# A change to a kernel

A Trainium2 kernel in raw Bass. Each change is traced through the code before it is run; then its result is given, and at the end why.

## The inputs

From the reference program:

~~~python
kernel_name = 'mk_hybrid_d1_jaxref_r4_2c368b'
~~~

The reference program's inputs, by name, type and shape:

~~~text
L0_attn_a_x: float32 [1, 2048, 512]
L0_attn_a_Wq: float32 [512, 512]
L0_attn_a_Wk: float32 [512, 512]
L0_attn_a_Wv: float32 [512, 512]
L0_attn_a_Wo: float32 [512, 512]
L0_attn_b_Wq: float32 [512, 2048]
L0_attn_b_Wk: float32 [512, 2048]
L0_attn_b_Wv: float32 [512, 2048]
L0_attn_b_conv_q_w: float32 [2048, 4]
L0_attn_b_conv_q_b: float32 [2048]
L0_attn_b_conv_k_w: float32 [2048, 4]
L0_attn_b_conv_k_b: float32 [2048]
L0_attn_b_conv_v_w: float32 [2048, 4]
L0_attn_b_conv_v_b: float32 [2048]
L0_attn_b_Wfa: float32 [512, 128]
L0_attn_b_Wfb: float32 [128, 2048]
L0_attn_b_A_log: float32 [16]
L0_attn_b_dt_bias: float32 [2048]
L0_attn_b_Wb: float32 [512, 16]
L0_attn_b_Wga: float32 [512, 128]
L0_attn_b_Wgb: float32 [128, 2048]
L0_attn_b_o_norm_w: float32 [128]
L0_attn_b_Wo: float32 [2048, 512]
L0_ffn_Wg: float32 [512, 8]
L0_ffn_bg: float32 [8]
L0_ffn_Wgate: float32 [6, 512, 256]
L0_ffn_bgate: float32 [6, 256]
L0_ffn_Wup: float32 [6, 512, 256]
L0_ffn_bup: float32 [6, 256]
L0_ffn_Wdown: float32 [6, 256, 512]
L0_ffn_bdown: float32 [6, 512]
L0_ffn_Ws_up: float32 [512, 512]
L0_ffn_bs_up: float32 [512]
L0_ffn_Ws_down: float32 [512, 512]
L0_ffn_bs_down: float32 [512]
~~~

## The kernel

This version passes the check below. Parts that the changes do not touch are left out, as marked.

~~~python
from contextlib import ExitStack, contextmanager
import concourse.bass as bass
from concourse import mybir
F32 = mybir.dt.float32
I32 = mybir.dt.int32
ALU = mybir.AluOpType
ACT = mybir.ActivationFunctionType
AX = mybir.AxisListType
P = 128
T = 2048
D = 512
NT = T // P
KC = D // P
EPS = 1e-5
NR = 6
NE = 8
FH = 256
HC = FH // P
SC = D // P
FT = 512
FN = T // FT
H = 16
HJ = 4
HE = 2
HU = HJ * HE
HG = H // HU
C = 32
TT = 256
TN = T // TT
RB = TT // P
HALO = 3
CH = TT // C
NG = HE * CH
HB = C // 2
LEVELS = 5
KEPS = 1e-6
UNITS = TN * HG
SLOTS = CH
PROJ = 3 * HU
RING = 6
JOB_BANKS = (4, 5, 6, 7)
K_ID, K_ONE, K_JM, K_MASK, K_EPS5, K_EPS6, K_JLT = 0, 128, 256, 260, 452, 453, 454
K_N = 518
D_EYE, D_ROW, D_M0 = 0, 256, 512
D_N = 514
# ... lines 46 to 67 left out
def delta_constants():
    import numpy as np
    c = np.zeros((P, D_N), np.float32)
    p = np.arange(P)
    c[:, D_EYE:D_EYE + HB * HB] = np.eye(HB, dtype=np.float32).reshape(-1)
    for m in range(8):
        c[:, D_ROW + m * C + m] = 1.0
    c[:, D_M0] = p % C < HB
    c[:, D_M0 + 1] = p % C >= HB
    return c
class Order:
    def __init__(self, eng, sem, base=0):
        self.eng, self.sem, self.base, self.n = eng, sem, base, 0
    def done(self, ins):
        ins.then_inc(self.sem, 1)
        self.n += 1
        return self.n
    def wait(self, n=None):
        self.eng.wait_ge(self.sem, self.base + (self.n if n is None else n))
@contextmanager
def stage_semaphores(nc):
    used = []
    def sem(name):
        used.append(nc.alloc_semaphore(name=name))
        return used[-1]
    yield sem
    nc.clear_and_free_semaphores(used)
    nc.all_engine_barrier()
def norm_stage(nc, tag, x_sb, xnt, ps, cst, gram=False, source=None, constants_from=None, ahead=None, store_to=None):
    with ExitStack() as c2:
        sem = c2.enter_context(stage_semaphores(nc))
        sb = lambda n, s: c2.enter_context(nc.sbuf_tensor(tag + n, s, F32))
# ... lines 100 to 103 left out
        xn = sb("xn", [P, 2, D])
        order = sem(tag + "dve_order")
        var_ready = sem(tag + "var_ready")
        std_ready = sem(tag + "std_ready")
# ... lines 108 to 113 left out
        with nc.Block() as block:
# ... lines 115 to 131 left out
            def _(dve):
                o = Order(dve, order)
                for i in range(NT):
                    if source is not None and i % 4 == 0:
# ... lines 136 to 156 left out
            def _(act):
                if constants_from is not None:
                    act.wait_ge(const_in, 16)
                act.wait_ge(var_ready, 1)
                act.activation(rstd[:, :], mv[:, :, 1], ACT.Sqrt, bias=cst[:, K_EPS5:K_EPS5 + 1]).then_inc(std_ready, 1)
                with act.Fori(0, NT // 2, 1) as ii:
                    for b in range(2):
                        i = ii * 2 + b
                        act.wait_ge(xn_read[b], ii + 1)
                        act.activation(xnt[:, :, bass.ds(i * P, P)],
                                       ps[:, b, :].rearrange("p (k t) -> p k t", k=KC), ACT.Copy).then_inc(bank_free[b], 1)
# ... lines 168 to 187 left out
def attention_stage(nc, x_sb, xnt, ps, cst, dram, ahead):
    with ExitStack() as c2:
        sem = c2.enter_context(stage_semaphores(nc))
        sb = lambda n, s: c2.enter_context(nc.sbuf_tensor("at_" + n, s, F32))
# ... lines 192 to 194 left out
        w_in = {n: sem("at_in_" + n) for n in w}
        g_upper, g_turned, g_ready, t1_ps, t1_ready, s_ps, neg_max, exp_ready, p_ready, r1_ps, r1_ready, m_ps, m_ready, order = (
            sem("at_" + n) for n in ("g_upper", "g_turned", "g_ready", "t1_ps", "t1_ready", "s_ps", "neg_max", "exp_ready", "p_ready",
                                     "r1_ps", "r1_ready", "m_ps", "m_ready", "order"))
        y_ps = [sem(f"at_y_ps{b}") for b in range(4)]
        y_read = [sem(f"at_y_read{b}") for b in range(4)]
        with nc.Block() as block:
            @block.sync
            def _(sp):
                for n in ("wk", "wq", "wo", "wvt"):
                    sp.dma_start(w[n][:, :, :], dram[n].rearrange("(k p) n -> p k n", p=P)).then_inc(w_in[n], 16)
                ahead(sp)
            @block.tensor
            def _(pe):
                def product(banks, lhs, rhs, signal):
                    for e in range(KC):
                        for k in range(KC):
                            last = pe.matmul(ps[:, banks + e, :], lhs[:, k, e * P:(e + 1) * P], rhs[:, k, :],
                                             start=(k == 0), stop=(k == KC - 1))
                        last.then_inc(signal, 1)
# ... lines 215 to 262 left out
            def _(dve):
                o = Order(dve, order)
                for e in range(KC):
                    dve.wait_ge(s_ps, e + 1)
# ... lines 267 to 278 left out
def ffn_stage(nc, tag, x_sb, xnt, ps, cst, dram, store_to, wg, wu, wgu_in):
    with ExitStack() as c2:
        sem = c2.enter_context(stage_semaphores(nc))
        sb = lambda n, s: c2.enter_context(nc.sbuf_tensor(tag + n, s, F32))
# ... lines 283 to 301 left out
        cmp_a, cmp_b = (wb[:, 0, 2 * n:2 * n + 2, :].rearrange("p a (b c d) -> p (a b) c d", c=NE, d=NE) for n in range(2))
        names = ("w_in", "wr_in", "wd_in", "wsu_in", "wsd_in", "wt_out", "order", "logits_ps", "logits_max",
                 "exp_ready", "probs_ready", "wt_ps", "wt_ready", "acc_ps", "acc_read", "stored", "gated")
        (w_in, wr_in, wd_in, wsu_in, wsd_in, wt_out, order, logits_ps, logits_max, exp_ready, probs_ready, wt_ps,
         wt_ready, acc_ps, acc_read, stored, gated) = (sem(tag + n) for n in names)
        up_ps, gate_ready, hid_ready, hid_read = ([sem(tag + f"{n}{b}") for b in range(2)]
# ... lines 308 to 310 left out
        NU = len(units)
        ALL = FN * NU
        routed = lambda v: NR * HC * (v // NU) + max(v % NU - SC, 0)
        wt_dram = nc.dram_tensor(tag + "weights_by_expert", [NT, NE, P], F32).ap()
        x_dram = store_to.rearrange("(n p) d -> n p d", p=P)
        with nc.Block() as block:
# ... lines 317 to 328 left out
                def spread(s):
                    if s >= 2:
                        for b in range(2):
                            sp.wait_ge(hid_ready[b], (s - 1) * NU // 2)
                    for n in range(NR):
                        sp.dma_start(wb[:, s % 2, n, :].rearrange("p (i t) -> p i t", t=P),
                                     wt_dram[4 * s:4 * s + 4, n, :].unsqueeze(0).broadcast_to([P, 4, P])).then_inc(wb_in[s % 2][n], 16)
# ... lines 336 to 426 left out
            def _(dve):
                o = Order(dve, order)
                step = lambda ins: (o.done(ins), o.wait())
                dve.wait_ge(wr_in, 32)
# ... lines 431 to 448 left out
                step(dve.reciprocal(sm[:, :], sm[:, :]))
                step(dve.tensor_tensor(pw[:, :, :], pw[:, :, :], sm[:, :].unsqueeze(2).broadcast_to([P, NT, NE]),
                                       ALU.mult))
                dve.memset(pw[:, :, NR:NR + 1], 1.0).then_inc(probs_ready, 1)
                dve.wait_ge(wt_ps, 1)
                dve.tensor_copy(wtp[:, :], ps[:, 3, 0:P]).then_inc(wt_ready, 1)
                for v in range(ALL):
                    s, (n, c) = v // NU, units[v % NU]
                    b = v % 2
                    if n < NR:
                        dve.wait_ge(up_ps[b], v // 2 + 1)
                        dve.wait_ge(gate_ready[b], (routed(v) - b) // 2 + 1)
                        dve.scalar_tensor_tensor(act_g[:, b, :], ps[:, 2 * b + 1, :], bu[:, n * HC + c:n * HC + c + 1],
                                                 act_g[:, b, :], ALU.add, ALU.mult).then_inc(gated, 1)
                        if c == 0:
                            dve.wait_ge(wb_in[s % 2][n], 16 * (s // 2 + 1))
                        dve.wait_ge(gated, routed(v) + 1)
                        dve.wait_ge(hid_read[b], v // 2)
                        dve.tensor_tensor(hid[:, b, :], act_g[:, b, :], wb[:, s % 2, n, :], ALU.mult).then_inc(hid_ready[b], 1)
                    if v % NU == 0 and s > 0 or v == ALL - 1:
                        e = s - 1 if v < ALL - 1 else s
                        for i in range(4):
                            dve.wait_ge(acc_ps, 4 * e + i + 1)
                            dve.tensor_tensor(x_sb[:, e * 4 + i, :], ps[:, 4 + i, :], x_sb[:, e * 4 + i, :],
                                              ALU.add).then_inc(acc_read, 1)
def main_jobs(k, sl):
    if sl in (3, 4):
        jobs = [("rows", k - 1, i, q) for q in (2 * sl - 6, 2 * sl - 5) for i in range(RB)]
    else:
        unit, first = {0: (k + 1, 8), 1: (k + 1, 12), 2: (k + 1, 16), 5: (k + 1, 20), 6: (k + 2, 0), 7: (k + 2, 4)}[sl]
        jobs = [("proj", unit, first + n, 0) for n in range(4)]
    return [(j[:3], j[3]) for j in jobs if 0 <= j[1] < UNITS]
def short_jobs(k, sl, at):
    w, w2, p = k + 1, k + 2, k - 1
    table = {(0, "long"): [("vrow", k, 1)], (0, "inner"): [("vrow", k, 2)], (0, "split"): [("vrow", k, 3)],
             (1, "inner"): [("gate", p, 0), ("gate", p, 1)], (1, "split"): [("gate", p, 2)], (1, "end"): [("gate", p, 3)],
             (2, "long"): [("turn", p, 0), ("turn", p, 1)], (2, "inner"): [("turn", p, 2)], (2, "split"): [("turn", p, 3)],
             (3, "states"): [("level", w, 0)], (3, "long"): [("level", w, 1)], (3, "end"): [("level", w, 2)],
             (4, "states"): [("sums", w, 0)], (4, "long"): [("level", w, 3)], (4, "end"): [("level", w, 4)],
             (5, "long"): [("level", w, 5)],
             (6, "long"): [("krow", w, 0), ("dec", w2, 0)], (6, "inner"): [("krow", w, 1), ("dec", w2, 1)],
             (6, "split"): [("dec", w2, 2)], (6, "end"): [("dec", w2, 3)],
             (7, "states"): [("cross", w, 0)], (7, "long"): [("krow", w, 2)], (7, "inner"): [("krow", w, 3), ("corner", w, 0)],
             (7, "end"): [("vrow", w, 0)]}
    once = {(1, "end"): ("beta", w, 0), (3, "split"): ("ga", w, 0), (4, "split"): ("fa", w2, 0)}.get((sl, at))
    jobs = [once] if once and once[1] % HG == 0 else []
    return [j for j in jobs + table.get((sl, at), []) if 0 <= j[1] < UNITS]
def place_jobs():
    order = []
    for k in range(-2, UNITS + 1):
        for sl in range(SLOTS):
            main = [j for j, _ in main_jobs(k, sl)]
            order += short_jobs(k, sl, "states") + main[0:2] + short_jobs(k, sl, "long") + short_jobs(k, sl, "inner")
            order += main[2:3] + short_jobs(k, sl, "split") + main[3:4] + short_jobs(k, sl, "end")
    last = {job: n for n, job in enumerate(order)}
    ends, used, place = {b: -1 for b in JOB_BANKS}, {b: 0 for b in JOB_BANKS}, {}
    for job in order:
        if job not in place:
            bank = min(JOB_BANKS, key=lambda b: ends[b])
            place[job] = (bank, used[bank])
            used[bank] += 1
            ends[bank] = last[job]
    return place
def delta_stage(nc, x_in, x_out, xnt_dram, ps, cst, d):
    with ExitStack() as c2:
        sem = c2.enter_context(stage_semaphores(nc))
        sb = lambda n, s: c2.enter_context(nc.sbuf_tensor("dl_" + n, s, F32))
        dcs = sb("dconst", [P, D_N])
        xt = sb("xt", [P, 2, KC, HALO + TT])
        xr = sb("xr", [P, RB, D])
        wab = sb("wab", [P, KC, 2 * P + H])
        wfb = sb("wfb", [P, HU * P])
        wgb = sb("wgb", [P, HU * P])
        wo = sb("wo", [P, 2, 2, D])
        wq = sb("wqkv", [P, RING, KC, P])
        par = sb("par", [P, H, 17])
        nega = sb("nega", [P, H])
        onw = sb("onw", [P, 1])
        qkv = sb("qkv", [P, 3, NG, HJ, C])
        dec = sb("dec", [P, NG, HJ, C])
        kq2 = sb("kq", [P, 2, 2, NG, HJ, C])
        kkt2 = sb("kkt", [P, 2, NG, P])
        val2 = sb("val", [P, 2, NG, P])
        amat2 = sb("amat", [P, 2, NG, 2, C])
        zd2 = sb("zd", [P, 2, NG, C])
        state = sb("state", [P, H, P])
        alt = sb("alt", [P, HU, P])
        sdec = sb("sdec", [P, HJ, HE, P])
        tot2 = sb("tot", [P, 2, NG, HJ])
        fa = sb("fa", [P, TT])
# ... lines 539 to 555 left out
        KK, QQ, VV = 0, 1, 2
# ... lines 557 to 577 left out
        KPS, UPS, OPS = 0, 1, 2
# ... lines 579 to 582 left out
        b_dram = nc.dram_tensor("betas", [H, TT], F32).ap()
        names = """const_ready wab_in par_in onw_in dc_in kps r_ready u_ps u_ready s_ps s_read sd_ready o_ps o_read o_squared tapped
            q_silu k_silu v_silu k_square q_square softplus_abs softplus_exp softplus_ln series near_ready softplus_sum decay_ready
            decayed late left early_keys tot_ready roots kap_ready blocks_ready solved halves z_ready ofac_var ofac_std ofac_ready
            scaled beta_out beta_in xt_in wfb_in wgb_in wo_read x_loaded x_stored nega_ready act_order dve_order
            pool_order""".split()
        s = {n: sem("dl_" + n) for n in names}
        full = {b: sem(f"dl_full{b}") for b in JOB_BANKS}
# ... lines 591 to 593 left out
        def wait_full(eng, *job):
            bank, n = place[job]
            eng.wait_ge(full[bank], n + 1)
        def wait_read(eng, *job):
            bank, n = place[job]
            eng.wait_ge(read[bank], n + 1)
        with nc.Block() as block:
            @block.sync
            def _(sp):
                def load_proj(n):
                    u, i = n // PROJ, n % PROJ
                    if n >= RING:
                        wait_full(sp, "proj", (n - RING) // PROJ, (n - RING) % PROJ)
                    sp.dma_start(wq[:, n % RING], d["dw_qkv"][u % HG, i]).then_inc(w_in[n % RING], 16)
                def load_wo(n):
                    if n >= 4 * UNITS:
                        return
                    u, q = (n - 2) // 4, (n - 2) % 4
                    if n >= 2 and q == 3:
                        wait_full(sp, "rows", u, RB - 1)
                    elif n >= 2:
                        sp.wait_ge(s["wo_read"], 3 * u + q + 1)
                    sp.dma_start(wo[:, n % 2], d["dwo"][n % (4 * HG)]).then_inc(wo_in[n % 2], 16)
# ... lines 617 to 630 left out
                for k in range(-2, UNITS + 1):
                    w, w2, p = k + 1, k + 2, k - 1
                    for sl in range(SLOTS):
                        for job, q in main_jobs(k, sl):
# ... lines 635 to 658 left out
                        if sl == 6 and 0 <= p < UNITS and p % HG == HG - 1:
# ... lines 660 to 663 left out
                            if p < UNITS - 1:
                                sp.wait_ge(s["x_stored"], 16 * (i + 1))
                                sp.dma_start(xr[:], x_in[i + 1]).then_inc(s["x_loaded"], 16)
                        if sl == 7 and 0 <= w2 < UNITS - 1:
                            wait_full(sp, "dec", w2, 3)
                            sp.dma_start(wfb[:], d["dwfb"][(w2 + 1) % HG]).then_inc(s["wfb_in"], 16)
                sp.wait_ge(s["x_stored"], 16 * TN)
            @block.gpsimd
            def _(pool):
# ... lines 673 to 678 left out
                def series(u):
                    pool.wait_ge(s["softplus_exp"], u + 1)
                    if u > 0:
                        pool.wait_ge(s["softplus_sum"], u)
                    for n, c in enumerate((1.0 / 3.0, -0.5, 1.0)):
                        if n == 0:
                            pool.tensor_scalar(poly[:, :], all_w, -0.25, c, ALU.mult, ALU.add).then_inc(s["series"], 1)
                        else:
                            pool.wait_ge(s["series"], 6 * u + 2 * n)
                            pool.tensor_scalar(poly[:, :], poly[:, :], c, None, ALU.add).then_inc(s["series"], 1)
                        pool.wait_ge(s["series"], 6 * u + 2 * n + 1)
                        pool.tensor_tensor(poly[:, :], poly[:, :], all_w, ALU.mult).then_inc(s["series"], 1)
                def near_zero(u):
                    if u >= 2:
                        pool.wait_ge(s["o_ps"], SLOTS * (u - 1))
                    pool.tensor_scalar(flat(kq(u)[:, 1]), all_w, 2.0 ** -6, None, ALU.is_lt).then_inc(s["near_ready"], 1)
                def o_scale(u):
                    pool.wait_ge(s["ofac_ready"], u + 1)
                    for n in range(4):
                        gs = slice(CH * (n % HE) + 4 * (n // HE), CH * (n % HE) + 4 * (n // HE) + 4)
                        pool.tensor_tensor(val(u)[:, gs, :], val(u)[:, gs, :], ofac[:, gs].unsqueeze(2).broadcast_to([P, 4, P]),
                                           ALU.mult).then_inc(s["scaled"], 1)
                def decayed(u, a):
                    pool.wait_ge(s["q_silu" if a == QQ else "k_silu"], u + 1)
                    pool.wait_ge(s["decay_ready"], u + 1)
                    pool.tensor_tensor(flat(kq(u)[:, a]), flat(qkv[:, a]), flat(dec[:]), ALU.mult).then_inc(s["decayed"], 1)
# ... lines 705 to 732 left out
                for k in range(-2, UNITS + 1):
                    w, w2, p = k + 1, k + 2, k - 1
                    prep, ahead, post = 0 <= w < UNITS, 0 <= w2 < UNITS, 0 <= p < UNITS
                    if prep:
                        near_zero(w)
# ... lines 738 to 745 left out
                    if ahead:
                        series(w2)
            @block.scalar
            def _(act):
# ... lines 750 to 757 left out
                def decay_state(k, sl):
                    n = SLOTS * k + sl
                    if sl == 0:
                        act.wait_ge(s["tot_ready"], k + 1)
                    if n > 0:
                        act.wait_ge(s["s_read"], n)
                    for e in range(HE):
                        for j in range(HJ):
                            last = act.activation(sdec[:, j, e, :], heads_state(k, sl)[:, HJ * e + j, :], ACT.Copy,
                                                  scale=tot(k)[:, CH * e + sl, j:j + 1])
                    last.then_inc(s["sd_ready"], 1)
                def take_o(u, sl):
                    n = SLOTS * u + sl
                    act.wait_ge(s["o_ps"], n + 1)
                    act.activation(by_half(val(u))[:, :, sl, :], ps[:, OPS, both].rearrange("p (e v) -> p e v", e=HE),
                                   ACT.Copy).then_inc(s["o_read"], 1)
                    act.wait_ge(s["o_read"], n + 1)
                    for e in range(HE):
                        if n >= 1:
                            act.wait_ge(s["o_squared"], HE * (n - 1) + e + 1)
                        act.activation(junk[:, e, :], val(u)[:, CH * e + sl, :], ACT.Square,
                                       accum_out=oss(u)[:, CH * e + sl:CH * e + sl + 1]).then_inc(s["o_squared"], 1)
                def take_u(k, sl):
                    act.wait_ge(s["u_ps"], SLOTS * k + sl + 1)
                    act.activation(ubuf[:, sl % 2], ps[:, UPS, both].rearrange("p (e v) -> p e v", e=HE),
                                   ACT.Copy).then_inc(s["u_ready"], 1)
# ... lines 784 to 799 left out
                def silu(u, a, signal):
                    for n in range(HU):
                        wait_read(act, "proj", u, HU * (1, 0, 2)[a] + n)
                    act.activation(flat(qkv[:, a]), flat(qkv[:, a]), ACT.Silu).then_inc(signal, 1)
                def rows_out(dst, *job):
                    bank = bank_of(*job)
                    wait_full(act, *job)
                    act.activation(by_half(dst)[:, :, 2 * job[2]:2 * job[2] + 2, :],
                                   ps[:, bank, :].rearrange("p (e c v) -> p e c v", e=HE, v=P), ACT.Copy).then_inc(read[bank], 1)
# ... lines 809 to 852 left out
                def inverse_norms(u):
                    f = kap(u).rearrange("p w g -> p (w g)")
                    wait_read(act, "sums", u, 0)
                    act.preload_act_table_set("natural_log_exp_and_others")
                    o.done(act.activation(kap(u).rearrange("p w g -> p g w"), by_block(turned)[:, :, 0:2], ACT.Ln, bias=eps6))
                    o.wait()
                    act.activation(f, f, ACT.Exp, scale=-0.5).then_inc(s["roots"], 1)
                def shorts(k, sl, at):
                    for job in short_jobs(k, sl, at):
                        if job[0] not in ("level", "turn", "sums", "cross", "corner"):
                            short(job)
                def taps(jobs):
                    for job, _ in jobs:
                        if job[0] == "proj":
                            tap(*job[1:])
                for k in range(-2, UNITS + 1):
                    w, w2, p = k + 1, k + 2, k - 1
                    run, prep, ahead, post = 0 <= k < UNITS, 0 <= w < UNITS, 0 <= w2 < UNITS, 0 <= p < UNITS
                    for sl in range(SLOTS):
                        main = main_jobs(k, sl)
                        if run:
                            decay_state(k, sl)
                        if sl == 0 and post:
                            take_o(p, SLOTS - 1)
                        elif sl > 0 and run:
                            take_o(k, sl - 1)
                        if sl == 3 and prep:
                            act.wait_ge(s["k_silu"], w + 1)
                            act.activation(kkt(w).rearrange("p g v -> p (g v)"), flat(qkv[:, KK]),
                                           ACT.Square).then_inc(s["k_square"], 1)
                        if sl == 7 and ahead:
                            for n in range(4):
                                wait_read(act, "dec", w2, n)
                            if post:
                                for i in range(RB):
                                    wait_full(act, "rows", p, i)
                            act.activation(all_w, flat(dec[:]), ACT.Abs).then_inc(s["softplus_abs"], 1)
                        taps(main[0:1])
                        shorts(k, sl, "states")
                        taps(main[1:2])
                        shorts(k, sl, "long")
                        if run:
                            take_u(k, sl)
                        if sl == 0 and prep:
                            act.wait_ge(s["softplus_exp"], w + 1)
                            if w >= 2:
                                act.wait_ge(s["kps"], SLOTS * (w - 1))
                            act.activation(flat(kq(w)[:, 0]), all_w, ACT.Ln, bias=one).then_inc(s["softplus_ln"], 1)
                            silu(w, QQ, s["q_silu"])
                        if sl == 2 and prep:
                            act.wait_ge(s["softplus_sum"], w + 1)
                            act.preload_act_table_set("natural_log_exp_and_others")
                            for n in range(HU):
                                h = head(w, n)
                                last = act.activation(one_head(dec, n), one_head(dec, n), ACT.Exp, scale=nega[:, h:h + 1])
                            last.then_inc(s["decay_ready"], 1)
                        if sl == 3 and prep:
                            act.wait_ge(s["q_silu"], w + 1)
                            if post:
                                wait_full(act, "turn", p, 3)
                            act.activation(val(w).rearrange("p g v -> p (g v)"), flat(qkv[:, QQ]),
                                           ACT.Square).then_inc(s["q_square"], 1)
                        if sl == 4 and prep:
                            inverse_norms(w)
                        if sl == 6 and prep:
                            silu(w, VV, s["v_silu"])
                        if sl == 7 and ahead:
                            act.wait_ge(s["softplus_abs"], w2 + 1)
                            act.preload_act_table_set("natural_log_exp_and_others")
                            act.activation(all_w, all_w, ACT.Exp, scale=-1.0).then_inc(s["softplus_exp"], 1)
                        shorts(k, sl, "inner")
                        taps(main[2:3])
                        shorts(k, sl, "split")
                        if sl == 2 and prep:
                            silu(w, KK, s["k_silu"])
                        taps(main[3:4])
                        shorts(k, sl, "end")
                        if sl == 1 and post:
                            act.wait_ge(s["ofac_var"], p + 1)
                            act.preload_act_table_set("natural_log_exp_and_others")
                            o.done(act.activation(ofac[:, :], ofac[:, :], ACT.Ln, bias=eps5))
                            o.wait()
                            act.activation(ofac[:, :], ofac[:, :], ACT.Exp, scale=-0.5).then_inc(s["ofac_std"], 1)
            @block.vector
            def _(dve):
                o = Order(dve, s["dve_order"])
                step = lambda ins: (o.done(ins), o.wait())
                dve.wait_ge(s["const_ready"], 1)
                dve.wait_ge(s["dc_in"], 16)
                dve.wait_ge(s["par_in"], 16)
                dve.wait_ge(s["onw_in"], 16)
                def residual(k, sl):
                    if sl % 2 == 0:
                        wait_read(dve, "vrow", k, sl // 2)
                    dve.wait_ge(s["kps"], SLOTS * k + sl + 1)
                    for e in range(HE):
                        g = CH * e + sl
                        last = dve.scalar_tensor_tensor(rbuf[:, e, :], ps[:, KPS, mid(e)], nkap(k)[:, g:g + 1], val(k)[:, g, :],
                                                        ALU.mult, ALU.add)
                    last.then_inc(s["r_ready"], 1)
                def add_state(k, sl):
                    n = SLOTS * k + sl
                    dve.wait_ge(s["sd_ready"], n + 1)
                    dve.wait_ge(s["s_ps"], n + 1)
                    dve.tensor_tensor(heads_state(k, sl + 1).rearrange("p (e j) v -> p j e v", e=HE), sdec[:, :, :, :],
                                      ps[:, 0:HJ, 0:HE * P].rearrange("p j (e v) -> p j e v", e=HE),
                                      ALU.add).then_inc(s["s_read"], 1)
                def convolve(u, i):
                    a, n = (QQ, KK, VV)[i // HU], i % HU
                    h, bank = head(u, n), bank_of("proj", u, i)
                    y_ = one_head(qkv[:, a], n)
                    tap_ = lambda dl: dve.scalar_tensor_tensor(y_, chunks(ps[:, bank, HALO - dl:HALO - dl + TT]),
                                                               par[:, h, 4 * a + 3 - dl:4 * a + 4 - dl], y_, ALU.mult, ALU.add)
                    dve.wait_ge(s["tapped"], PROJ * u + i + 1)
                    step(tap_(1))
                    step(tap_(2))
                    tap_(3).then_inc(read[bank], 1)
                def choose(u):
                    ln, mask = flat(kq(u)[:, 0]), flat(kq(u)[:, 1])
                    dve.wait_ge(s["near_ready"], u + 1)
                    dve.wait_ge(s["series"], 6 * u + 6)
                    dve.wait_ge(s["softplus_ln"], u + 1)
                    dve.tensor_copy(waited[:, 0:1], cst[:, K_ONE:K_ONE + 1])
                    step(dve.copy_predicated(ln, mask.bitcast(I32), poly[:, :]))
                    dve.scalar_tensor_tensor(flat(dec[:]), flat(dec[:]), 0.0, flat(kq(u)[:, 0]),
                                             ALU.max, ALU.add).then_inc(s["softplus_sum"], 1)
                def late_tokens(u, lv):
                    m = 1 << (lv - 1)
                    nb = HU * TT // (2 * m)
                    dv = flat(dec[:]).rearrange("p (n r m) -> p n r m", r=2, m=m)
                    late = kq(u).rearrange("p a g j t -> p a (g j t)").rearrange("p a (n r m) -> p a n r m", r=2, m=m)[:, :, :, 1, :]
                    wait_full(dve, "level", u, lv)
                    if lv > 1:
                        dve.wait_ge(s["left"], LEVELS * u + lv - 1)
                    dve.tensor_tensor(late, late, dv[:, :, 0, 0:1].unsqueeze(1).broadcast_to([P, 2, nb, m]),
                                      ALU.mult).then_inc(s["late"], 1)
                    dve.wait_ge(s["late"], LEVELS * u + lv)
                    dve.tensor_tensor(dv[:, :, 0, 0:1], dv[:, :, 0, 0:1], dv[:, :, 1, 0:1], ALU.mult).then_inc(s["left"], 1)
# ... lines 991 to 1007 left out
                def whole_decay(u):
                    dve.wait_ge(s["left"], LEVELS * (u + 1))
                    dve.tensor_copy(tot(u), dec[:, :, :, 0]).then_inc(s["tot_ready"], 1)
                def turn_beta(u):
                    dve.wait_ge(s["beta_in"], 16 * HU * (u // HG + 1))
                    o.done(dve.transpose(bt, bbt[:, u % HG, :]))
                    mark[("bt", u)] = o.n
                def norm_rows(u):
                    bank = bank_of("sums", u, 0)
                    wait_full(dve, "sums", u, 0)
                    dve.transpose(turned[:].rearrange("p g t -> p (g t)"), ps[:, bank, :]).then_inc(read[bank], 1)
                def norm_tables(u):
                    kapk = kap(u)[:, 0, :]
                    o.wait(mark[("bt", u)])
                    dve.wait_ge(s["roots"], u + 1)
                    o.done(dve.tensor_tensor(kb1, kapk, bt[:, 0:NG], ALU.mult))
                    dve.tensor_scalar(nkap(u), kapk, -1.0, None, ALU.mult).then_inc(s["kap_ready"], 1)
                    o.wait()
                    step(dve.tensor_tensor(kbd.rearrange("p (r g) -> p r g", r=2), kb1.unsqueeze(1).broadcast_to([P, 2, NG]),
                                           kapk.unsqueeze(1).broadcast_to([P, 2, NG]), ALU.mult))
                    step(dve.transpose(kbt, kbd))
                    step(dve.tensor_scalar(kbs[:, 0:HB], kbt[:, 0:HB], m0, None, ALU.mult))
                    step(dve.scalar_tensor_tensor(kbs[:, 0:HB], kbt[:, HB:C], m1, kbs[:, 0:HB], ALU.mult, ALU.add))
                def blocks_out(u):
                    wait_read(dve, "level", u, LEVELS)
                    x1 = turned[:].rearrange("p g t -> p (g t)").rearrange("p (t c) -> p t c", c=C)
                    step(dve.transpose(turned[:].rearrange("p g t -> p (g t)"),
                                       amat(u)[:, :, 0, :].rearrange("p g (h t) -> p t h g", h=2)))
                    step(dve.tensor_scalar(nd, x1[:, :, 0:HB], m0, None, ALU.mult))
                    step(dve.scalar_tensor_tensor(nd, x1[:, :, HB:C], m1, nd, ALU.mult, ALU.add))
                    step(dve.tensor_tensor(nd, nd, kbs[:, 0:HB].unsqueeze(2).broadcast_to([P, HB, HB]), ALU.mult))
                    dve.tensor_tensor(y, eye, nd, ALU.subtract).then_inc(s["blocks_ready"], 1)
                def blocks_in(u):
                    yx = turned[:].rearrange("p g t -> p (g t)").rearrange("p (t c) -> p t c", c=C)
                    dve.wait_ge(s["solved"], u + 1)
                    o.done(dve.tensor_scalar(yx[:, :, 0:HB], y, m0, None, ALU.mult))
                    step(dve.tensor_scalar(yx[:, :, HB:C], y, m1, None, ALU.mult))
                    step(dve.transpose(zd(u).rearrange("p g (h t) -> p t h g", h=2),
                                       turned[:].rearrange("p g t -> p (g t)")))
                    dve.transpose(turned[:].rearrange("p g t -> p (g t)"),
                                  zd(u).rearrange("p g t -> p (g t)")).then_inc(s["halves"], 1)
                def cross_out(u):
                    bank = bank_of("cross", u, 0)
                    wait_full(dve, "cross", u, 0)
                    dve.tensor_tensor(xcr[:, :, 0:HB], ps[:, bank, 0:NG * HB].rearrange("p (g t) -> p g t", t=HB),
                                      kbd[:, 0:NG].unsqueeze(2).broadcast_to([P, NG, HB]), ALU.mult).then_inc(read[bank], 1)
                def corner_in(u):
                    bank = bank_of("corner", u, 0)
                    wait_full(dve, "corner", u, 0)
                    dve.tensor_tensor(zd(u)[:, :, HB:C], zd(u)[:, :, HB:C],
                                      ps[:, bank, 0:NG * HB].rearrange("p (g t) -> p g t", t=HB),
                                      ALU.subtract).then_inc(read[bank], 1)
                    wait_read(dve, "corner", u, 0)
                    dve.tensor_tensor(zd(u), zd(u), kb1.unsqueeze(2).broadcast_to([P, NG, C]),
                                      ALU.mult).then_inc(s["z_ready"], 1)
                def o_var(u):
                    kapq = kap(u)[:, 1, :]
                    dve.wait_ge(s["o_squared"], HE * SLOTS * (u + 1))
                    step(dve.tensor_tensor(ofac[:, :], oss(u), kapq, ALU.mult))
                    dve.scalar_tensor_tensor(ofac[:, :], ofac[:, :], 1.0 / (P * P), kapq, ALU.mult,
                                             ALU.mult).then_inc(s["ofac_var"], 1)
                def o_factor(u):
                    dve.wait_ge(s["ofac_std"], u + 1)
                    dve.scalar_tensor_tensor(ofac[:, :], ofac[:, :], float(P) ** -0.5, kap(u)[:, 1, :],
                                             ALU.mult, ALU.mult).then_inc(s["ofac_ready"], 1)
                def gated(u, n):
                    bank = bank_of("turn", u, n)
                    if n == 0:
                        for j in range(4):
                            wait_read(dve, "gate", u, j)
                    wait_full(dve, "turn", u, n)
                    o_ = sg[:, HJ * (n % HE):HJ * (n % HE) + HJ, P * (n // HE):P * (n // HE) + P]
                    dve.scalar_tensor_tensor(o_, ps[:, bank, :].rearrange("p (j t) -> p j t", j=HJ), onw[:, 0:1], o_,
                                             ALU.mult, ALU.mult).then_inc(read[bank], 1)
                def add_rows(u, n):
                    bank = bank_of("rows", u, n)
                    if n == 0 and u % HG == 0:
                        dve.wait_ge(s["x_loaded"], 16 * (u // HG + 1))
                    if u % HG > 0:
                        wait_read(dve, "rows", u - 1, n)
                    wait_full(dve, "rows", u, n)
                    dve.tensor_tensor(xr[:, n, :], ps[:, bank, :], xr[:, n, :], ALU.add).then_inc(read[bank], 1)
                mark = {}
                for k in range(-2, UNITS + 1):
                    w, w2, p = k + 1, k + 2, k - 1
                    run, prep, ahead, post = 0 <= k < UNITS, 0 <= w < UNITS, 0 <= w2 < UNITS, 0 <= p < UNITS
                    done_before = {0: [(w, 7), (w, 8), (w, 9)], 1: [(w, 11), (w, 12), (w, 13)], 2: [(w, 15), (w, 16), (w, 17)],
                                   3: [(w, 19)], 4: [], 5: [(w, 20)], 6: [(w, 22), (w, 23), (w2, 0), (w2, 1)],
                                   7: [(w2, 3), (w2, 4), (w2, 5)]}
                    done_behind = {0: [(w, 10)], 1: [(w, 14)], 2: [(w, 18)], 3: [], 4: [], 5: [(w, 21)], 6: [(w2, 2)], 7: [(w2, 6)]}
                    def convolutions(table, sl):
                        for u, i in table[sl]:
                            if 0 <= u < UNITS:
                                convolve(u, i)
                    for sl in range(SLOTS):
                        if run:
                            residual(k, sl)
                        if sl == 2 and post:
                            o_factor(p)
                        if sl == 3 and post:
                            gated(p, 2)
                            gated(p, 3)
                        if sl == 3 and prep:
                            level_take(w, 0)
                        if sl == 4 and prep:
                            late_tokens(w, 2)
                            level_take(w, 2)
                            norm_rows(w)
                        if sl == 5 and post:
                            for n in range(RB):
                                add_rows(p, n)
                        if sl == 5 and prep:
                            late_tokens(w, 4)
                            level_take(w, 4)
                        if sl == 7 and prep:
                            cross_out(w)
                        convolutions(done_before, sl)
                        if sl in (3, 4, 5) and prep:
                            late_tokens(w, 2 * sl - 5)
                        if run:
                            add_state(k, sl)
                        if sl == 5 and prep:
                            whole_decay(w)
                        if sl in (3, 4, 5) and prep:
                            level_take(w, 2 * sl - 5)
                        if sl == 1 and prep:
# ... lines 1134 to 1137 left out
                        if sl == 5 and prep:
                            blocks_out(w)
                        convolutions(done_behind, sl)
                        if sl == 2 and post:
                            gated(p, 0)
# ... lines 1143 to 1150 left out
            def _(pe):
                def keys_state(k, sl):
                    n = SLOTS * k + sl
                    if n > 0:
                        pe.wait_ge(s["s_read"], n)
                    for e in range(HE):
                        for j in range(HJ):
                            last = pe.matmul(ps[part(j), KPS, mid(e)], kq(k)[:, 0, CH * e + sl, j, :],
                                             heads_state(k, sl)[:, HJ * e + j, :], start=True, stop=True)
                    last.then_inc(s["kps"], 1)
                def output_state(u, sl):
                    n = SLOTS * u + sl
                    if n > 0:
                        pe.wait_ge(s["o_read"], n)
                    pe.wait_ge(s["s_read"], n + 1)
                    for e in range(HE):
                        for j in range(HJ):
                            pe.matmul(ps[part(j), OPS, mid(e)], kq(u)[:, 1, CH * e + sl, j, :], heads_state(u, sl)[:, HJ * e + j, :],
                                      start=(e == 0), stop=False, skip_group_check=True)
                def output_inner(u, sl):
                    pe.wait_ge(s["u_ready"], SLOTS * u + sl + 1)
                    for e in range(HE):
                        for j in range(HJ):
                            last = pe.matmul(ps[part(j), OPS, mid(e)], amat(u)[part(j), CH * e + sl, 1, :],
                                             ubuf[part(j), sl % 2, e, :], start=False, stop=True, skip_group_check=True)
                    last.then_inc(s["o_ps"], 1)
                def solve_u(k, sl):
                    n = SLOTS * k + sl
                    if sl == 0:
                        pe.wait_ge(s["z_ready"], k + 1)
                    pe.wait_ge(s["r_ready"], n + 1)
                    for e in range(HE):
                        for j in range(HJ):
                            last = pe.matmul(ps[part(j), UPS, mid(e)], zd(k)[part(j), CH * e + sl, :], rbuf[part(j), e, :],
                                             start=True, stop=True)
                    last.then_inc(s["u_ps"], 1)
                def state_step(k, sl):
                    n = SLOTS * k + sl
                    if sl % 2 == 0:
                        wait_read(pe, "krow", k, sl // 2)
                    if n > 0:
                        pe.wait_ge(s["o_read"], n)
                    pe.wait_ge(s["u_ready"], n + 1)
                    for e in range(HE):
                        for j in range(HJ):
                            last = pe.matmul(ps[:, j, P * e:P * e + P], kkt(k)[part(j), CH * e + sl, :], ubuf[part(j), sl % 2, e, :],
                                             start=True, stop=True)
                    last.then_inc(s["s_ps"], 1)
                def claim(job):
                    bank, n = place[job]
                    if n > 0:
                        pe.wait_ge(read[bank], n)
                    return bank
                def main_job(job, q):
# ... lines 1205 to 1214 left out
                    else:
                        if q == 0:
                            for e in range(HE):
                                wait_read(pe, "turn", u, HE * i + e)
                        if i == 0:
                            pe.wait_ge(wo_in[q % 2], 16 * (2 * u + q // 2 + 1))
# ... lines 1221 to 1227 left out
                def by_rows(bank, src, n):
                    for m in range(4):
                        g = CH * (m // 2) + 2 * n + m % 2
                        last = pe.transpose(ps[:, bank, P * m:P * m + P], src[:, g].rearrange("p j t -> p (j t)"), ident)
                    return last
                def heads_pair(bank, weights, n, rhs):
                    for i in range(2):
                        last = pe.matmul(ps[:, bank, TT * i:TT * i + TT], weights[:, P * (2 * n + i):P * (2 * n + i) + P], rhs,
                                         start=True, stop=True)
                    return last
                def short_job(job):
# ... lines 1239 to 1256 left out
                    elif kind in ("fa", "ga", "beta"):
# ... lines 1258 to 1260 left out
                        for m in range(KC):
                            last = pe.matmul(ps[0:c1 - c0, bank, 0:TT], wab[:, m, c0:c1], xt[:, u // HG % 2, m, HALO:],
                                             start=(m == 0), stop=(m == KC - 1))
                    elif kind == "turn":
                        pe.wait_ge(s["scaled"], 4 * u + n + 1)
                        by_chunk = ps[:, bank, :].rearrange("p (j c t) -> p c j t", j=HJ, t=C)
# ... lines 1267 to 1292 left out
                                last = pe.matmul(ps[part(j), bank, C * g:C * g + C], qkv[:, KK, g, j, :], qkv[:, QQ, g, j, :],
                                                 start=True, stop=True)
                    else:
                        m = 1 << (n - 1)
                        if n == 1:
                            pe.wait_ge(s["decayed"], 2 * u + 2)
                        else:
                            pe.wait_ge(s["late"], LEVELS * u + n - 1)
                            pe.wait_ge(s["early_keys"], LEVELS * u + n - 1)
                        for g in range(NG):
                            for j in range(HJ):
                                rhs = kq(u)[:, :, g, j, :].rearrange("p w (e r m) -> p w e r m", r=2, m=m)[:, :, :, 1, :]
                                last = pe.matmul(ps[part(j), bank, C * g:C * g + C], qkv[:, KK, g, j, :], rhs,
                                                 start=True, stop=True)
                    last.then_inc(full[bank], 1)
                def all_short(k, sl, at):
                    for job in short_jobs(k, sl, at):
                        short_job(job)
                def all_main(jobs):
                    for job, q in jobs:
                        main_job(job, q)
                pe.wait_ge(s["const_ready"], 1)
                pe.wait_ge(s["dc_in"], 16)
                for k in range(-2, UNITS + 1):
                    run = 0 <= k < UNITS
                    for sl in range(SLOTS):
                        main = main_jobs(k, sl)
                        previous = (k - 1, SLOTS - 1) if sl == 0 else (k, sl - 1)
                        put_out = 0 <= previous[0] < UNITS
                        if run:
                            keys_state(k, sl)
                        if put_out:
                            output_state(*previous)
                        all_short(k, sl, "states")
                        if put_out:
                            output_inner(*previous)
                        all_main(main[0:2])
                        all_short(k, sl, "long")
                        if run:
                            solve_u(k, sl)
                        all_short(k, sl, "inner")
                        all_main(main[2:3])
                        if run:
                            state_step(k, sl)
                        all_short(k, sl, "split")
                        all_main(main[3:4])
                        all_short(k, sl, "end")
def program(nc, d, out, until=9):
    with ExitStack() as ctx:
        sem = lambda n: ctx.enter_context(nc.semaphore(n))
        ps = ctx.enter_context(nc.psum_tensor("psum", [P, 8, 512], F32))
        cst = ctx.enter_context(nc.sbuf_tensor("constants_sb", [P, K_N], F32))
        x1 = nc.dram_tensor("x_after_attention", [T, D], F32).ap()
        x2 = nc.dram_tensor("x_after_experts", [T, D], F32).ap()
        x3 = nc.dram_tensor("x_after_delta", [T, D], F32).ap()
        xnt_dram = nc.dram_tensor("xn_transposed", [P, KC, T], F32).ap()
        def gates_weights(c2, n):
            wg = c2.enter_context(nc.sbuf_tensor(f"wgate{n}", [P, NR, KC, FH], F32))
            wu = c2.enter_context(nc.sbuf_tensor(f"wup{n}", [P, NR, KC, FH], F32))
            wgu_in = sem(f"wgu_in{n}")
            def ahead(sp):
                sp.dma_start(wg[:], d["wgate"]).then_inc(wgu_in, 16)
                sp.dma_start(wu[:], d["wup"]).then_inc(wgu_in, 16)
            return wg, wu, wgu_in, ahead
        with ExitStack() as c2:
            x_sb = c2.enter_context(nc.sbuf_tensor("x1_sb", [P, NT, D], F32))
            xnt = c2.enter_context(nc.sbuf_tensor("xnt1_sb", [P, KC, T], F32))
            wg, wu, wgu_in, ahead = gates_weights(c2, 1)
            norm_stage(nc, "n1_", x_sb, xnt, ps, cst, gram=True, source=d["x"], constants_from=d["constants"])
            attention_stage(nc, x_sb, xnt, ps, cst, d, ahead)
            norm_stage(nc, "n2_", x_sb, xnt, ps, cst)
            ffn_stage(nc, "f1_", x_sb, xnt, ps, cst, d, x2 if until > 1 else out, wg, wu, wgu_in)
            if until == 1:
                return
            norm_stage(nc, "n3_", x_sb, xnt, ps, cst, store_to=xnt_dram)
        by_tile = lambda x: x.rearrange("(m n p) d -> m p n d", n=RB, p=P)
        delta_stage(nc, by_tile(x2), by_tile(x3 if until > 2 else out), xnt_dram, ps, cst, d)
        if until == 2:
            return
        with ExitStack() as c2:
            x_sb = c2.enter_context(nc.sbuf_tensor("x3_sb", [P, NT, D], F32))
            xnt = c2.enter_context(nc.sbuf_tensor("xnt3_sb", [P, KC, T], F32))
# ... lines 1375 to 1377 left out
def arrange(inputs):
    import numpy as np
    f = {k.split("L0_")[1]: np.asarray(v) for k, v in inputs.items()}
    rows = lambda a, k: a.reshape(k, P, -1).transpose(1, 0, 2)
    d = {"constants": constants(), "x": f["attn_a_x"][0]}
# ... lines 1383 to 1408 left out
def kernel(**inputs):
    import numpy as np
    import concourse.bacc as bacc
    from concourse.bass_utils import run_bass_kernel_spmd
    arrays = arrange(inputs)
    nc = bacc.Bacc("TRN2", target_bir_lowering=False, num_devices=1)
    d = {n: nc.dram_tensor("in_" + n, a.shape, mybir.dt.from_np(a.dtype), kind="ExternalInput").ap()
         for n, a in arrays.items()}
    out = nc.dram_tensor("out", (T, D), F32, kind="ExternalOutput").ap()
    program(nc, d, out)
    r = run_bass_kernel_spmd(nc, [{"in_" + n: a for n, a in arrays.items()}], core_ids=[0])
    return r.results[0]["out"].reshape(1, T, D)
~~~

## The check

Each version is built for the chip and then run in the instruction-level simulator with its race detector on. The run must end, and the outputs must be finite and agree with the reference within bounds. A version can fail by a data race, a semaphore race, a deadlock, NaN or inf, wrong values, a read of memory that it has not written, or a refusal by the build. The simulator fills memory that was never written with NaN and refuses most reads of bytes that still belong to an earlier tile.

## Change 1, to the kernel above

~~~diff
--- before.py
+++ after.py
@@ -1091,10 +1091,10 @@
                 for k in range(-2, UNITS + 1):
                     w, w2, p = k + 1, k + 2, k - 1
                     run, prep, ahead, post = 0 <= k < UNITS, 0 <= w < UNITS, 0 <= w2 < UNITS, 0 <= p < UNITS
-                    done_before = {0: [(w, 7), (w, 8), (w, 9)], 1: [(w, 11), (w, 12), (w, 13)], 2: [(w, 15), (w, 16), (w, 17)],
-                                   3: [(w, 19)], 4: [], 5: [(w, 20)], 6: [(w, 22), (w, 23), (w2, 0), (w2, 1)],
-                                   7: [(w2, 3), (w2, 4), (w2, 5)]}
-                    done_behind = {0: [(w, 10)], 1: [(w, 14)], 2: [(w, 18)], 3: [], 4: [], 5: [(w, 21)], 6: [(w2, 2)], 7: [(w2, 6)]}
+                    done_before = {0: [(w, 7), (w, 8)], 1: [(w, 11), (w, 12)], 2: [(w, 15), (w, 16)], 3: [(w, 19)], 4: [], 5: [(w, 20)],
+                                   6: [(w, 22), (w, 23), (w2, 0)], 7: [(w2, 3), (w2, 4)]}
+                    done_behind = {0: [(w, 9), (w, 10)], 1: [(w, 13), (w, 14)], 2: [(w, 17), (w, 18)], 3: [], 4: [], 5: [(w, 21)],
+                                   6: [(w2, 1), (w2, 2)], 7: [(w2, 5), (w2, 6)]}
                     def convolutions(table, sl):
                         for u, i in table[sl]:
                             if 0 <= u < UNITS:
~~~

### Trace

1. The diff has one hunk, in the vector engine's unit loop. In `done_before`/`done_behind`, six entries change table: `(w, 9)` in slot 0, `(w, 13)` in slot 1, `(w, 17)` in slot 2, `(w2, 1)` in slot 6, `(w2, 5)` in slot 7 move behind, and no entry moves in slots 3 to 5. That is five moves, not six. Touched: `qkv`, `par`, PSUM banks 4 to 7, the `tapped` waits and the `read[bank]` increments.

2. Is any convolution lost or reordered against another? Slot 0 ran 7, 8, 9, then 10; it now runs 7, 8, then 9, 10. Slots 1, 2, 6 and 7 behave alike. The sequence 0..23 per unit stays the same. What changes is that `add_state(k, sl)` (in slot 1 `choose(w)` too) now stands in front of the moved call.

3. What does `add_state` wait for? `dve.wait_ge(s["s_ps"], n + 1)` and `sd_ready`. `s_ps` comes from the PE's `state_step(k, sl)`, issued after `all_main(main[0:2])`, the "long" jobs, `solve_u`, the "inner" jobs and `all_main(main[2:3])`. So any PE claim in that stretch must not need a `read` from a moved convolution.

4. How are banks assigned? `place_jobs` takes `min(JOB_BANKS, key=lambda b: ends[b])`, and `ends` is the last index of the job. Only `rows` jobs recur (slots 3 and 4). Elsewhere each job has one index, so the four banks rotate: the fourth job after X takes X's bank. `claim` then does `pe.wait_ge(read[bank], n)`, which needs X's reader, here `tap_(3).then_inc(read[bank], 1)`.

5. Slot 0, moved 9. PE jobs after proj 9 and before `state_step`: vrow 1, vrow 2, proj 10. These are three, so bank reuse begins with vrow 3 in "split", after `state_step`. No cycle.

6. Slot 1, moved 13. Jobs after it: gate 0, gate 1, proj 14, again three; gate 2 in "split" is the fourth. With k=0 there are no gates, so fewer still. This slot is fine.

7. Slot 2, moved 17. Jobs after it: turn 0 and turn 1 ("long"), turn 2 ("inner"), proj 18 (`main[2:3]`). Proj 18 is the fourth and takes the bank of 17, before `state_step(k, 2)`. At k=0, p=-1 and the turns are absent, so the problem needs k≥1.

8. Slot 6, moved `(w2, 1)`. Jobs after proj (w2, 1): `("krow", w, 0)`, `("dec", w2, 0)` in "long", `("krow", w, 1)`, `("dec", w2, 1)` in "inner". The fourth, dec 1, takes the bank of proj 1. At k=0, w=1 and w2=2 are valid and `run` is true. There are no rows jobs yet (p=-1), and slot 5's jobs 20, 21, level 5, 22, 23 have single ends, so the rotation holds.

9. Follow k=0, sl=6. The PE reaches dec (2, 1) and needs `read` of proj (2, 1), incremented only by `convolve(2, 1)`. The vector engine has done `(1, 22)`, `(1, 23)`, `(2, 0)` and stands in `add_state(0, 6)`, waiting for `s_ps` 7. That comes from `state_step(0, 6)`, behind dec (2, 1) on the PE. The Trainium skill's TensorE page says matmuls start and complete in program order; only weight loads move ahead, so the PE cannot skip to it. Each waits for the other. The old table had `(w2, 1)` before `add_state`, so it broke this cycle.

10. Could a different increment satisfy the claim? The `read[bank]` count needed is the ordinal of dec (2, 1), which includes the release of proj (2, 1). Earlier jobs on that bank are already counted. The call of `claim` inside `short_job` and `main_job` is in left-out lines; the helper and its count are printed and nothing else guards bank reuse.

11. Slot 7, moved 5: krow 2, krow 3, corner, then proj 6, the fourth. The same cycle would arise. For k=-2 and -1 no `add_state` runs, so those units get through.

12. Other readers: `silu` for QQ needs convolution 7, for KK 15, for VV 23, all still before `add_state` in their slots. No further fault there.

13. Weighing: the cycle at k=0, slot 6 is met first and holds on every schedule, since both queues are fixed; slot 7 and slot 2 of later units would repeat it. The forecast is a deadlock between the tensor and vector engines.

Verdict before the run: it deadlocks (chance of passing: 3 in 100).

### Result

The version deadlocked.

~~~text
DeadlockException: Deadlock detected!
simulate(): machine quiescent with 25 timeline(s) still parked — deadlock:
  core 0 I-10882: parked on SemWait { wait: SyncWait { sync_type: semaphore, id: 110, ant_name: Some("dl_s_ps"), wait_mode: sem_ge_imm, wait_value: Some(7), wait_reg: None }, receive_overhead_ns: 7 }
  core 0 I-17071: parked on SemWait { wait: SyncWait { sync_type: semaphore, id: 161, ant_name: Some("dl_read5"), wait_mode: sem_ge_imm, wait_value: Some(22), wait_reg: None }, receive_overhead_ns: 29 }
[cut]
~~~

## Why change 1 failed

Another version passed the same check. Against the failing version (the hunks that bear on the fault; 3 others are left out):

~~~diff
--- before.py
+++ after.py
@@ -498,8 +498,8 @@
     for k in range(-2, UNITS + 1):
         for sl in range(SLOTS):
             main = [j for j, _ in main_jobs(k, sl)]
-            order += short_jobs(k, sl, "states") + main[0:2] + short_jobs(k, sl, "long") + short_jobs(k, sl, "inner")
-            order += main[2:3] + short_jobs(k, sl, "split") + main[3:4] + short_jobs(k, sl, "end")
+            order += short_jobs(k, sl, "states") + main[0:1] + short_jobs(k, sl, "long") + short_jobs(k, sl, "inner")
+            order += main[1:3] + short_jobs(k, sl, "split") + main[3:4] + short_jobs(k, sl, "end")
     last = {job: n for n, job in enumerate(order)}
     ends, used, place = {b: -1 for b in JOB_BANKS}, {b: 0 for b in JOB_BANKS}, {}
     for job in order:
@@ -1091,10 +1090,10 @@
                 for k in range(-2, UNITS + 1):
                     w, w2, p = k + 1, k + 2, k - 1
                     run, prep, ahead, post = 0 <= k < UNITS, 0 <= w < UNITS, 0 <= w2 < UNITS, 0 <= p < UNITS
-                    done_before = {0: [(w, 7), (w, 8)], 1: [(w, 11), (w, 12)], 2: [(w, 15), (w, 16)], 3: [(w, 19)], 4: [], 5: [(w, 20)],
-                                   6: [(w, 22), (w, 23), (w2, 0)], 7: [(w2, 3), (w2, 4)]}
-                    done_behind = {0: [(w, 9), (w, 10)], 1: [(w, 13), (w, 14)], 2: [(w, 17), (w, 18)], 3: [], 4: [], 5: [(w, 21)],
-                                   6: [(w2, 1), (w2, 2)], 7: [(w2, 5), (w2, 6)]}
+                    done_before = {0: [(w, 7), (w, 8), (w, 9)], 1: [(w, 11), (w, 12), (w, 13)], 2: [(w, 15), (w, 16), (w, 17)],
+                                   3: [(w, 19)], 4: [], 5: [(w, 20)], 6: [(w, 22), (w, 23), (w2, 0), (w2, 1)],
+                                   7: [(w2, 3), (w2, 4), (w2, 5)]}
+                    done_behind = {0: [(w, 10)], 1: [(w, 14)], 2: [(w, 18)], 3: [], 4: [], 5: [(w, 21)], 6: [(w2, 2)], 7: [(w2, 6)]}
                     def convolutions(table, sl):
                         for u, i in table[sl]:
                             if 0 <= u < UNITS:
@@ -1326,12 +1325,12 @@
                         all_short(k, sl, "states")
                         if put_out:
                             output_inner(*previous)
-                        all_main(main[0:2])
+                        all_main(main[0:1])
                         all_short(k, sl, "long")
                         if run:
                             solve_u(k, sl)
                         all_short(k, sl, "inner")
-                        all_main(main[2:3])
+                        all_main(main[1:3])
                         if run:
                             state_step(k, sl)
                         all_short(k, sl, "split")
~~~

The parked wait `dl_s_ps` at 7 is `add_state(0, 6)`: `dve.wait_ge(s["s_ps"], n + 1)` with n = 6. The other, `dl_read5` at 22, matches a tensor-engine `claim`. Counting `place_jobs`: 13 jobs at k = -2, 44 at k = -1, and 27 in slots 0 to 5 of k = 0, so proj (2, 0) is job 84, proj (2, 1) job 85 and dec (2, 1) job 89. Four banks rotate, so 85 and 89 share bank 5, with ordinals 21 and 22. The claim of dec (2, 1) therefore needs the release of proj (2, 1), made by `tap_(3).then_inc(read[bank], 1)`. The change put that convolution in `done_behind`, after `add_state`. But `state_step(0, 6)`, which raises `s_ps` to 7, is issued behind dec (2, 1).

Putting the five entries back into `done_before` cures it: those tables are the first kernel's, which passed. The repair's new job order also gives dec (2, 1) the bank of proj (2, 0), index 88 after 84, already convolved before `add_state`.

Deciding rule: the cycle comes from the code; in-order matmuls come from the Trainium skill's TensorE page. A chip would hang too, since only weight loads are pulled ahead there.

The trace in hindsight. The forecast was right. Steps 8 and 9 decided it: dec (2, 1) is the fourth job after proj (2, 1), and `state_step(0, 6)` stands behind it. The message settles the pair by its two values, 7 and 22. Step 1 is false in "six entries change table"; it lists five and corrects itself on the spot. Step 10's "nothing else guards bank reuse" rests on left-out lines, and the placement of the `claim` call does too; the parked `dl_read5` wait supports that placement. The cycles that steps 7 and 11 name in slots 2 and 7 were not reached by this run. The passing version has neither: its `done_before` holds `(w, 17)` and `(w2, 5)` again.

To carry over. When a reader that frees a rotating PSUM bank is moved behind a wait on the tensor engine, count the jobs that engine claims before the awaited instruction: the fourth one after, with four banks, needs that reader.
